# A change to a kernel

A Trainium2 kernel in raw Bass. Each change is traced through the code before it is run; then its result is given, and at the end why.

## The inputs

From the reference program:

~~~python
kernel_name = 'mk_flamingo_gated_d2_seqx_r2_9564f7'
~~~

The reference program's inputs, by name, type and shape:

~~~text
x: float32 [2, 1024, 512]
ctx_512: float32 [2, 2048, 256]
g_xattn: float32 [2]
g_ffn: float32 [2]
L0_xattn_Wk: float32 [512, 512]
L0_xattn_bk: float32 [512]
L0_xattn_Wq: float32 [512, 512]
L0_xattn_bq: float32 [512]
L0_xattn_Wv: float32 [512, 512]
L0_xattn_bv: float32 [512]
L0_xattn_Wck: float32 [256, 512]
L0_xattn_bck: float32 [512]
L0_xattn_Wcq: float32 [512, 512]
L0_xattn_bcq: float32 [512]
L0_xattn_Wcv: float32 [256, 512]
L0_xattn_bcv: float32 [512]
L0_xattn_Wp: float32 [512, 512]
L0_xattn_bp: float32 [512]
L0_ffn_Ws: float32 [512, 8]
L0_ffn_bs: float32 [8]
L0_ffn_W1: float32 [8, 512, 2048]
L0_ffn_b1: float32 [8, 2048]
L0_ffn_W2: float32 [8, 2048, 512]
L0_ffn_b2: float32 [8, 512]
L1_xattn_Wq: float32 [512, 512]
L1_xattn_bq: float32 [512]
L1_xattn_Wk: float32 [256, 512]
L1_xattn_bk: float32 [512]
L1_xattn_Wv: float32 [256, 512]
L1_xattn_bv: float32 [512]
L1_xattn_Wo: float32 [512, 512]
L1_xattn_bo: float32 [512]
L1_ffn_Wr: float32 [512, 8]
L1_ffn_W1: float32 [8, 512, 2048]
L1_ffn_b1: float32 [8, 2048]
L1_ffn_W2: float32 [8, 2048, 512]
L1_ffn_b2: float32 [8, 512]
~~~

## The kernel

This version passes the check below. Parts that the changes do not touch are left out, as marked.

~~~python
from contextlib import ExitStack
import concourse.bass as bass
import numpy as np
from concourse import mybir
F32 = mybir.dt.float32
F32R = mybir.dt.float32r
BF16 = mybir.dt.bfloat16
FP16 = mybir.dt.float16
I32 = mybir.dt.int32
ALU = mybir.AluOpType
ACT = mybir.ActivationFunctionType
AX = mybir.AxisListType
P = 128
B, T, D = 2, 1024, 512
TC, CC = 2048, 256
HEADS, HD = 16, 32
GH = P // HD
NG = HEADS // GH
UNITS = B * NG
BLK = 512
N = B * T
NTILE = N // P
E, F = 8, 2048
FT = F // P
# ... lines 25 to 27 left out
DMA = 16
class Phase:
# ... lines 30 to 34 left out
    def __exit__(self, *what):
        if self.sems and what[0] is None and self.name != "keep":
            numbers = sorted(s.num for s in self.sems)
            runs = [n for n in numbers if n - 1 not in numbers]
            for first, after in zip(runs, runs[1:] + [numbers[-1] + 1]):
                self.nc.all_engine_barrier(
                    sems_to_clear=range(first, max(n for n in numbers if n < after) + 1))
        return self.stack.__exit__(*what)
    def sb(self, name, shape, dtype=F32):
        return self.stack.enter_context(self.nc.sbuf_tensor(f"{self.name}_{name}", shape, dtype))
    def ps(self, name, shape=(P, BLK), dtype=F32):
        return self.stack.enter_context(self.nc.psum_tensor(f"{self.name}_{name}", list(shape), dtype))
    def sem(self, name):
        self.sems.append(self.stack.enter_context(self.nc.semaphore(f"{self.name}_{name}")))
        return self.sems[-1]
def constants(nc, keep, g_xattn, g_ffn):
# ... lines 51 to 56 left out
    with Phase(nc, "const") as ph:
# ... lines 58 to 60 left out
        filled, made, loaded, done, ends = (ph.sem(x) for x in ("filled", "made", "loaded", "done", "ends"))
        with nc.Block() as block:
            @block.sync
            def _(sp):
                sp.dma_start(c["gates"][:, 0:2], g_xattn.partition_broadcast(P)).then_inc(loaded, DMA)
                sp.dma_start(c["gates"][:, 2:4], g_ffn.partition_broadcast(P)).then_inc(loaded, DMA)
# ... lines 67 to 71 left out
                pool.iota(sloti[:, :], pattern=[[1, BLK]], base=0, channel_multiplier=0).then_inc(filled, 1)
                pool.wait_ge(filled, 3)
                pool.affine_select(out=c["ident"][:, :], in_=zero[:, :], compare_op=ALU.not_equal, fill=1.0,
                                   base=0, pattern=[[-1, P]], channel_multiplier=1)
                pool.affine_select(out=tri[:, 0, :], in_=zero[:, :], compare_op=ALU.is_ge, fill=LOW,
                                   base=0, pattern=[[-1, P]], channel_multiplier=1)
                pool.affine_select(out=tri[:, 1, :], in_=zero[:, :], compare_op=ALU.is_ge, fill=LOW,
                                   base=0, pattern=[[1, P]], channel_multiplier=-1)
                pool.affine_select(out=tri[:, 2, :], in_=c["onesf"][:, :], compare_op=ALU.is_gt, fill=0.0,
                                   base=0, pattern=[[1, P]], channel_multiplier=-1).then_inc(made, 1)
            @block.vector
            def _(dve):
                dve.wait_ge(made, 1)
                dve.tensor_copy(c["identr"][:, :], c["ident"][:, :])
                dve.tensor_copy(c["maskq"][:, :], tri[:, 0, :])
                dve.tensor_copy(c["maskk"][:, :], tri[:, 1, :])
                dve.tensor_copy(c["lowerb"][:, :], tri[:, 2, :])
                dve.tensor_copy(c["onesb"][:, :], c["onesf"][:, :])
                dve.tensor_copy(c["slot"][:, :], sloti[:, :]).then_inc(done, 1)
                dve.wait_ge(done, 1)
            @block.scalar
            def _(act):
                act.wait_ge(loaded, 2 * DMA)
                act.activation(c["tanhg"][:, :], c["gates"][:, :], ACT.Tanh).then_inc(ends, 1)
                act.wait_ge(ends, 1)
    return c
def project(nc, name, c, src, tokens, width, norm, rows_out, cols_out):
    C, NT, J = width // P, BLK // P, tokens // BLK
# ... lines 100 to 113 stand in the diff
        rstd = ph.sb("rstd", [P, NT])
        high = ph.sb("high", [P, RING, BLK], F32R)
        lowp = ph.sb("lowp", [P, RING, BLK], F32R)
# ... lines 117 to 167 stand in the diff
                with pool.Fori(1, B * J) as i:
                    pool.wait_ge(x_used, i)
                    pool.sem_inc(x_asked, 1)
                    pool.dma_start(xin[:, :, :], src[bass.ds(i * BLK, BLK), :].rearrange("(t p) d -> p t d", p=P)
# ... lines 172 to 221 stand in the diff
                            op = dve.bn_stats(stats[:, t, :], xin[:, t, :])
                        op.then_inc(chain, 1)
                        dve.wait_ge(chain, i * links + 1)
                        dve.sem_inc(stats_ready, 1)
                        for t in range(NT):
                            op = dve.bn_aggr(mv[:, t, :], stats[:, t, :])
                        op.then_inc(var_ready, 1)
# ... lines 229 to 235 stand in the diff
                        op.then_inc(normed, 1)
                        dve.wait_ge(normed, i + 1)
# ... lines 238 to 251 stand in the diff
                            dve.wait_ge(split_high, i * n_rows + rows)
                            dve.scalar_tensor_tensor(out=lowp[:, s, :], in0=bank[s][:, :],
                                                     scalar=br[:, k // 4, k % 4:k % 4 + 1],
# ... lines 255 to 264 stand in the diff
        self.kind, self.buf, self.keys, self.causal = kind, buf, keys, causal
        self.kb = keys // P
        self.steps = []
        for qb in range(T // BLK):
            n = min(self.kb, (qb + 1) * BLK // P) if causal else self.kb
            whole = qb * BLK // P + 1 if causal else n
            self.steps += [(qb, kb, max(0, kb * P - qb * BLK) if causal else 0, kb == n - 1,
                            n > 4 and (kb == 0 or kb % 2 == 1) and kb < min(n - 2, whole)) for kb in range(n)]
        self.maxima = []
        for qt in range(T // P):
            n = (qt + 1) * P if causal else keys
            self.maxima += [(qt, h, part, min(BLK, n - part * BLK)) for h in range(GH)
                            for part in range((n + BLK - 1) // BLK)]
    def groups(self):
        out = []
        for m, (qt, h, part, _) in enumerate(self.maxima):
            if part % 2:
                out[-1].append(m)
            else:
                out.append([m])
        return out
    def adds(self, n):
        return sum(x[4] and x[1] > 0 for x in self.steps[:n])
    def gathers(self, n):
        return sum(x[4] and x[1] == 0 for x in self.steps[:n])
    def pooled_block(self, s):
        return any(x[4] for x in self.steps if x[0] == self.steps[s][0])
    def first_sum(self, s):
        return all(x[4] for x in self.steps[:s] if x[0] == self.steps[s][0])
def timetable(b_job, a_job, late):
# ... lines 295 to 299 left out
    for s in range(n + 1):
# ... lines 301 to 303 left out
        if s:
            cols, last, pooled = BLK - b_job.steps[s - 1][2], b_job.steps[s - 1][3], b_job.steps[s - 1][4]
            if last and not b_job.first_sum(s - 1) and b_job.pooled_block(s - 1):
# ... lines 307 to 312 left out
    for ahead in range(0, 2000, 50):
        events, done, now, reduced, rows_at = [], 0, 0.0, [0.0, 0.0], None
        for k, place in enumerate(places):
# ... lines 316 to 334 left out
def attention(nc, name, c, jobs, body, repeats, sources, yT, ring=2):
# ... lines 336 to 338 left out
    with Phase(nc, name) as ph:
        KS = {b: ph.sb(f"keys{b}", [P, GH, size[b]], F32R) for b in bufs}
        QS = {b: ph.sb(f"queries{b}", [P, GH, T], F32R) for b in bufs}
        VS = {b: ph.sb(f"values{b}", [P, size[b] // P, P]) for b in bufs}
        RING = ring
        probs = ph.sb("probs", [P, RING, GH, BLK])
        psums = ph.sb("psums", [P, GH, BLK])
        pooled_sum, gathered = ph.sem("pooled_sum"), ph.sem("gathered")
# ... lines 347 to 357 left out
        loaded = {b: ph.sem(f"loaded{b}") for b in bufs}
        (scored, exped, valued, max_ready, max_read, top_ready, row_ready, row_set, normed, y_stored, inverted,
         ones_set, cleared) = (
            ph.sem(x) for x in ("scored", "exped", "valued", "max_ready", "max_read", "top_ready", "row_ready",
                                "row_set", "normed", "y_stored", "inverted", "ones_set", "cleared"))
        group_ready, group_read = ph.sem("group_ready"), ph.sem("group_read")
        drained = ph.sem("drained")
        buffer_free = ph.sem("buffer_free")
# ... lines 366 to 386 left out
        in_body = windows[1:1 + body]
        per = counts(in_body)
        assert per["maxima"] % 2 == 0 and per["steps"] % RING == 0
        for k in range(1, repeats):
            later = windows[1 + k * body:1 + (k + 1) * body]
            assert [x[3] for x in later] == [x[3] for x in in_body]
        def run(eng, emit):
            emit(windows[0], 0, counts([]))
            with eng.Fori(0, repeats) as i:
                for k in range(body):
                    emit(windows[1 + k], i, counts(windows[:1 + k]))
            for k in range(1 + repeats * body, len(windows)):
                before = counts(windows[:k])
                emit(windows[k], repeats, {x: before[x] - repeats * per[x] for x in before})
        def uses(w):
            job = jobs[w]
            k = sum(1 for q in jobs[:w] if q.buf == job.buf)
            r = sum(1 for q in jobs[:body] if q.buf == job.buf)
            return (k, r) if w < repeats * body else (k - repeats * r, r)
        def unit(w):
            r = sum(1 for q in jobs[:body] if q.kind == jobs[w].kind)
            k = sum(1 for q in jobs[:w] if q.kind == jobs[w].kind)
            return (k, r) if w < repeats * body else (k - repeats * r, r)
        with nc.Block() as block:
            @block.sync
            def _(sp):
                def load(w, i, ahead, top_unit=None):
# ... lines 414 to 420 left out
                    for row, half in ((0, 0), (1, 1), (2, 0)):
                        sp.dma_start(KS[job.buf][row * HD:(row + 1) * HD, :, :].bitcast(F32),
                                     keys[bass.ds(u, 1), :, half, :].rearrange("u (h d) n -> (u d) h n", d=HD)
                                     ).then_inc(done, DMA)
                    for row, half in ((0, 0), (1, 0), (2, 1)):
                        sp.dma_start(QS[job.buf][row * HD:(row + 1) * HD, :, :].bitcast(F32),
                                     queries[bass.ds(u, 1), :, half, :].rearrange("u (h d) n -> (u d) h n", d=HD)
                                     ).then_inc(done, DMA)
                    for half in range(2):
                        t = job.kb // 2
                        sp.dma_start(VS[job.buf][:, half * t:(half + 1) * t, :],
                                     values[bass.ds(u, 1), half * t * P:(half + 1) * t * P, :]
                                     .rearrange("u (t p) f -> p (u t) f", p=P)).then_inc(done, DMA)
                sp.sem_inc(row_set, 1)
                sp.sem_inc(y_stored, 1)
                for b in bufs:
                    load(next(w for w, j in enumerate(jobs) if j.buf == b), 0, 0)
                def emit(window, i, n):
# ... lines 439 to 446 left out
                    if b is not None:
                        sp.wait_ge(normed, i * per["qblocks"] + (n["qblocks"] + T // BLK + 1))
                        k, r = unit(w)
                        sp.dma_start(yT[bass.ds(i * r + k, 1), :, :].rearrange("u p n -> (u p) n"), y[:, :]
                                     ).then_inc(y_stored, DMA)
                    later = [q for q in range(w + 1, len(jobs)) if b is not None and jobs[q].buf == b.buf]
                    if later:
                        sp.wait_ge(valued, i * per["steps"] + (n["steps"] + RING + len(b.steps)))
                        ahead = sum(1 for z in jobs[w:later[0]] if z.kind == b.kind)
                        if w < body and (repeats - 1) * body + later[0] >= len(jobs):
                            sp.sem_inc(buffer_free, 1)
# ... lines 458 to 464 left out
            def _(pool):
# ... lines 466 to 468 left out
                pool.sem_inc(pooled_sum, 1)
                def emit(window, i, n):
                    _, b, _, _ = window
                    for s, (qb, kb, n0, last, pooled) in enumerate(b.steps if b else []):
                        if not pooled or kb == 0:
                            continue
# ... lines 475 to 477 left out
                        for pr in range(2):
                            heads = slice(2 * pr, 2 * pr + 2)
# ... lines 480 to 487 left out
            def _(pe):
                pe.sem_inc(valued, RING)
                def emit(window, i, n):
# ... lines 491 to 495 left out
                    def row_scores(out, m):
                        qt, h, part, cols = a.maxima[m]
                        mm = pe.matmul(out[:, 0:cols], QS[a.buf][0:3 * HD, h, qt * P:(qt + 1) * P],
                                       KS[a.buf][0:3 * HD, h, part * BLK:part * BLK + cols],
                                       start=True, stop=True)
                        if a.causal and part * BLK + cols == (qt + 1) * P:
                            mm = pe.matmul(out[:, cols - P:cols], c["identr"][:, :], c["maskq"][:, :],
                                           start=False, stop=True, skip_group_check=True)
                        return mm
                    for event in events:
                        if event[0] == "scores":
# ... lines 507 to 512 left out
                            mm = pe.matmul(sc[pr][:, hh, n0:], KS[b.buf][0:3 * HD + 1, h, kb * P:(kb + 1) * P],
                                           QS[b.buf][0:3 * HD + 1, h, qb * BLK + n0:(qb + 1) * BLK],
                                           start=True, stop=True)
                            if diag:
                                mm = pe.matmul(sc[pr][:, hh, n0:n0 + P], c["identr"][:, :], c["maskk"][:, :],
                                               start=False, stop=True, skip_group_check=True)
                            if hh == 1:
                                mm.then_inc(scored, 1)
# ... lines 521 to 529 left out
                        elif event[0] == "group":
# ... lines 531 to 535 left out
                            for n_bank, m in enumerate(a.groups()[g]):
                                mm = row_scores(sc[g % 2][:, n_bank, :], m)
                            mm.then_inc(group_ready, 1)
# ... lines 539 to 544 left out
                        elif event[0] in ("values", "sums", "gathered sums"):
                            s = event[1]
                            qb, kb, n0, last, pooled = b.steps[s]
                            ones = c["onesf"][:, 0:HD]
                            if event[0] == "values":
# ... lines 550 to 552 left out
                                acc, first = pv, kb == 0
                                right = psums if pooled and kb == 0 else probs[:, (steps + s) % RING]
                            elif event[0] == "sums":
                                acc, first, right = den, b.first_sum(s), probs[:, (steps + s) % RING]
                            else:
                                k = n["adds"] + b.adds(s)
                                pe.wait_ge(pooled_sum, i * (2 * per["adds"]) + (2 * k + 1))
                                acc, first, right = den, False, psums
                            for h in range(GH):
                                left = VS[b.buf][:, kb, h * HD:(h + 1) * HD] if event[0] == "values" else ones
                                start = 0 if event[0] == "gathered sums" else n0
                                mm = pe.matmul(acc[h * HD:(h + 1) * HD, start:], left, right[:, h, start:],
                                               start=first, stop=last and event[0] != "gathered sums",
                                               skip_group_check=True)
                            if event[0] == "gathered sums":
                                mm.then_inc(gathered, 1)
                            elif event[0] == "sums" or pooled:
                                mm.then_inc(valued, 1)
# ... lines 571 to 574 left out
            def _(act):
                act.sem_inc(exped, 2)
                act.sem_inc(gathered, 1)
                def emit(window, i, n):
                    w, b, _, events = window
                    steps = n["steps"]
                    for event in events:
                        if event[0] == "sums" and b.steps[event[1]][3]:
                            s = event[1]
                            q = n["qblocks"] + b.steps[s][0]
                            act.wait_ge(normed, i * per["qblocks"] + (q + 1))
                            act.wait_ge(valued, i * per["steps"] + (steps + s + 1 + RING))
                            act.activation(denom[:, :], den[:, :], ACT.Copy).then_inc(drained, 1)
                        if event[0] != "scores" or event[2] % 2 == 0:
                            continue
# ... lines 590 to 605 left out
            def _(dve):
                dve.sem_inc(max_read, 2)
                dve.sem_inc(drained, 1)
                dve.sem_inc(normed, 1)
# ... lines 610 to 613 left out
                def emit(window, i, n):
                    w, b, a, events = window
                    maxima = n["maxima"]
                    for event in events:
                        if event[0] == "max":
                            qt, h, part, cols = a.maxima[event[1]]
                            item = maxima + event[1]
                            dve.wait_ge(max_ready, i * per["maxima"] + (item + 1))
                            dve.tensor_reduce(parts[a.kind][:, h * (T // P) + qt, part:part + 1],
                                              mx[item % 2][:, 0:cols], AX.X, ALU.max).then_inc(max_read, 1)
                        elif event[0] == "group":
# ... lines 625 to 629 left out
                            for k, m in enumerate(ms):
                                first, width = (m[0], len(m)) if isinstance(m, list) else (m, 1)
                                qt, h, part, cols = a.maxima[first]
                                op = dve.tensor_reduce(parts[a.kind][:, h * (T // P) + qt, part:part + width],
# ... lines 634 to 643 left out
                        elif event[0] == "rows":
# ... lines 645 to 650 left out
                            dve.sem_inc(max_read, ROWS)
                        elif event[0] == "sums" and b.steps[event[1]][3]:
# ... lines 653 to 662 left out
                            dve.tensor_tensor(out, numer[:, :], denom[:, :], ALU.mult).then_inc(normed, 1)
                            dve.wait_ge(normed, i * per["qblocks"] + (q + 2))
                run(dve, emit)
def out_stage(nc, name, c, yT, w_out, b_out, gate, res, dst, xn_dst, w_router, b_router, logits):
    C, NT, J = D // P, BLK // P, T // BLK
    with Phase(nc, name) as ph:
        wo = ph.sb("wo", [P, C, D])
        bo = ph.sb("bo", [P, D])
        wr = ph.sb("wr", [P, C, E])
        br = ph.sb("br", [P, E])
        yin = [ph.sb(f"yin{n}", [P, C, BLK]) for n in range(len(yT))]
        yt = ph.sb("yt", [P, C, BLK]) if len(yT) > 1 else yin[0]
        y_ready = ph.sem("y_ready")
        xres = ph.sb("xres", [P, NT, D])
        xnew = ph.sb("xnew", [P, NT, D])
        tmp = ph.sb("tmp", [P, NT, D])
        xn = ph.sb("xn", [P, NT, D])
        xT = ph.sb("xT", [P, C, BLK])
# ... lines 681 to 684 left out
        bank = [ph.ps(f"bank{n}") for n in range(4)]
        turn = [ph.ps(f"turn{n}") for n in range(2)]
        lg = ph.ps("lg", (P, NT, E))
        (weights, y_in, res_in, used, product, sum_ready, stats_ready, var_ready, std_ready, rstd_ready, xn_ready,
         turned, xT_ready, routed, copied, x_stored, xn_stored, cleared) = (
            ph.sem(x) for x in ("weights", "y_in", "res_in", "used", "product", "sum_ready", "stats_ready",
                                "var_ready", "std_ready", "rstd_ready", "xn_ready", "turned", "xT_ready", "routed",
                                "copied", "x_stored", "xn_stored", "cleared"))
        banks_read = ph.sem("banks_read")
        n_weights = 4 if b_router is not None else 3
        BLOCKS = B * J
        with nc.Block() as block:
            @block.sync
            def _(sp):
                sp.dma_start(wo[:, :, :], w_out.rearrange("(c p) n -> p c n", p=P)).then_inc(weights, DMA)
                sp.dma_start(bo[:, :], b_out.partition_broadcast(P)).then_inc(weights, DMA)
                sp.dma_start(wr[:, :, :], w_router.rearrange("(c p) n -> p c n", p=P)).then_inc(weights, DMA)
                if b_router is not None:
                    sp.dma_start(br[:, :], b_router.partition_broadcast(P)).then_inc(weights, DMA)
                def rows(tensor, i):
                    return tensor[i * BLK:(i + 1) * BLK, :].rearrange("(t p) d -> p t d", p=P)
                for i in range(BLOCKS + 1):
                    if i < BLOCKS:
                        if i > 0:
                            if len(yT) > 1:
                                sp.wait_ge(y_ready, i)
                            else:
                                sp.wait_ge(product, i * NT)
# ... lines 713 to 719 left out
                    if i > 0:
                        sp.wait_ge(sum_ready, i)
                        sp.dma_start(rows(dst, i - 1), xnew[:, :, :]).then_inc(x_stored, DMA)
# ... lines 723 to 727 left out
            def _(pe):
                pe.wait_ge(weights, DMA * n_weights)
                def products(i, first=False):
# ... lines 731 to 736 left out
                    for t in range(NT):
                        for ch in range(C):
                            mm = pe.matmul(bank[t][:, :], yt[:, ch, t * P:(t + 1) * P], wo[:, ch, :],
                                           start=ch == 0, stop=ch == C - 1)
                        mm.then_inc(product, 1)
                def scores(i):
                    pe.wait_ge(xn_ready, i)
                    for ch in range(C):
                        pe.wait_ge(xT_ready, i * C - C + ch + 1)
                        for t in range(NT):
                            mm = pe.transpose(turn[ch % 2][:, t * P:(t + 1) * P], xn[:, t, ch * P:(ch + 1) * P],
                                              c["ident"][:, :])
                        mm.then_inc(turned, 1)
                    pe.wait_ge(xT_ready, i * C + 2)
                    pe.wait_ge(copied, i)
                    for t in range(NT):
                        for ch in range(C):
                            mm = pe.matmul(lg[:, t, :], xT[:, ch, t * P:(t + 1) * P], wr[:, ch, :],
                                           start=ch == 0, stop=ch == C - 1)
                    mm.then_inc(routed, 1)
# ... lines 757 to 762 left out
            def _(act):
                with act.Fori(0, BLOCKS) as i:
                    act.wait_ge(var_ready, i + 1)
                    act.activation(std[:, :], mv[:, :, 1], ACT.Sqrt, bias=c["eps"][:, :]).then_inc(std_ready, 1)
            @block.vector
            def _(dve):
                dve.sem_inc(xT_ready, 2)
                dve.sem_inc(copied, 1)
                if b_router is None:
                    dve.memset(br[:, :], 0.0).then_inc(cleared, 1)
                    dve.wait_ge(cleared, 1)
                dve.wait_ge(weights, DMA * n_weights)
                def add_heads(i, first=False):
                    if len(yT) > 1:
                        dve.wait_ge(y_in, i * (len(yT) * DMA) + len(yT) * DMA)
                        if not first:
                            dve.wait_ge(product, i * NT)
                        dve.tensor_tensor(yt[:, :, :], yin[0][:, :, :], yin[1][:, :, :], ALU.add
                                          ).then_inc(y_ready, 1)
                def add_bias(i):
                    for t in range(NT):
                        dve.wait_ge(product, i * NT + t + 1)
                        op = dve.tensor_tensor(tmp[:, t, :], bank[t][:, :], bo[:, :], ALU.add)
                    op.then_inc(banks_read, 1)
                def residual_and_norm(i, first=False):
# ... lines 788 to 796 left out
                    op.then_inc(stats_ready, 1)
                    dve.wait_ge(stats_ready, i + 1)
                    dve.sem_inc(cleared, 1)
                    for t in range(NT):
                        op = dve.bn_aggr(mv[:, t, :], stats[:, t, :])
                    op.then_inc(var_ready, 1)
                    dve.wait_ge(std_ready, i + 1)
# ... lines 804 to 811 left out
                def copy_turned(i):
                    for ch in range(C):
                        dve.wait_ge(turned, i * C - C + ch + 1)
                        dve.tensor_copy(xT[:, ch, :], turn[ch % 2][:, :]).then_inc(xT_ready, 1)
                    dve.wait_ge(routed, i)
                    dve.tensor_tensor(logits[:, bass.ds(i * NT - NT, NT), :], lg[:, :, :],
                                      br[:, :].unsqueeze(1).to_broadcast([P, NT, E]), ALU.add).then_inc(copied, 1)
# ... lines 819 to 832 left out
def route(nc, name, c, logits, k, gate, index, weight):
# ... lines 834 to 836 left out
    with Phase(nc, name) as ph:
# ... lines 838 to 861 left out
        chain, counted, summed, expd, hot_ready, hot_used, numbered, max_off = (
            ph.sem(x) for x in ("chain", "counted", "summed", "expd", "hot_ready", "hot_used", "numbered", "max_off"))
# ... lines 864 to 867 left out
        with nc.Block() as block:
# ... lines 869 to 878 left out
            def _(pe):
# ... lines 880 to 889 left out
                for e in range(E):
                    pe.wait_ge(hot_ready, e + 1)
                    for st in range(ST):
                        for t in range(NTILE):
                            mm = pe.matmul(lists[:, e, st, :], hot[:, e % 2, t, st * P:(st + 1) * P],
                                           rec[:, t, e, :], start=t == 0, stop=t == NTILE - 1)
                    mm.then_inc(hot_used, 1)
            @block.vector
            def _(dve):
                links = [0]
                def link(op):
                    links[0] += 1
                    op.then_inc(chain, 1)
                    dve.wait_ge(chain, links[0])
# ... lines 904 to 979 left out
def experts(nc, name, c, xn, acc, index, weight, k, w1, b1, w2, b2, gelu):
    ST, C = k // P, D // P
    UP = 2 if ST > 2 else 4
    PART = 4
    HALF = FT // PART
    CHUNKS = 2 * HALF
    RING, GF = 4, 2 * BLK // k
    AHEAD = RING - 1
    TURNS = {HALF + 1: range(0, C // 2), HALF + 2: range(C // 2, C)}
    with Phase(nc, name) as ph:
        raw = ph.sb("raw", [P, RING, PART * BLK])
        wH = ph.sb("wH", [P, RING, PART * BLK], F32R)
        wL = ph.sb("wL", [P, RING, PART * BLK], F32R)
# ... lines 993 to 998 left out
        xH = ph.sb("xH", [P, C, k], F32R)
        xL = ph.sb("xL", [P, C, k], F32R)
# ... lines 1001 to 1008 left out
        turn = [ph.ps(f"turn{n}") for n in range(2)]
        (b1_in, b2_in, b1_turned, b1_ready, idx_ready, turned, x_high, xT_ready, high_made, low_made, raised,
         gelued, h_ready, lowered, summed, down_read, y_ready, out_ready, asked, added) = (
            ph.sem(x) for x in ("b1_in", "b2_in", "b1_turned", "b1_ready", "idx_ready", "turned", "x_high",
                                "xT_ready", "high_made", "low_made", "raised", "gelued", "h_ready", "lowered",
                                "summed", "down_read", "y_ready", "out_ready", "asked", "added"))
        raw_in = [ph.sem(f"raw_in{n}") for n in range(RING)]
        gathered, scattered = (c["keep"].sem(f"{name}_{x}") for x in ("gathered", "scattered"))
# ... lines 1017 to 1024 left out
        with nc.Block() as block:
# ... lines 1026 to 1044 left out
            def _(pool):
# ... lines 1046 to 1055 left out
                def body(e, last):
                    if not last:
                        gather(e + 1)
                    for st in range(ST):
                        pool.wait_ge(y_ready, e * ST + (st + 1))
                        pool.sem_inc(asked, 1)
                        pool.indirect_dma_start(acc, bass.IndirectOffsetOnAxis(ap=idx_out[:, st:st + 1], axis=0),
                                                yo[:, st, :], None, compute_op=ALU.add).then_inc(scattered, DMA)
                        pool.wait_ge(scattered, e * (ST * DMA) + (st + 1) * DMA)
                        pool.sem_inc(added, 1)
# ... lines 1066 to 1068 left out
            def _(pe):
                def turn_tokens(e, chs=range(C)):
                    pe.wait_ge(gathered, e * (ST * DMA) + ST * DMA)
                    for ch in chs:
                        pe.wait_ge(xT_ready, e * C + (ch + 1))
                        for st in range(ST):
                            mm = pe.transpose(turn[ch % 2][:, st * P:(st + 1) * P], xg[:, st, ch * P:(ch + 1) * P],
                                              c["ident"][:, :])
                        mm.then_inc(turned, 1)
                def body(e, last):
                    pe.wait_ge(xT_ready, e * C + (C + 2))
                    for m in range(CHUNKS):
                        pe.wait_ge(low_made, e * CHUNKS + (m + 1 + RING))
                        high, low = wH[:, m % RING, :], wL[:, m % RING, :]
                        if m < HALF:
                            for f in range(PART):
                                ft = m * PART + f
                                pe.wait_ge(gelued, e * FT + (ft + 1))
                                n = 0
                                for ch in range(C):
                                    cols = slice(ch * BLK + f * P, ch * BLK + (f + 1) * P)
                                    for w, x in ((high, xH), (high, xL), (low, xH)):
                                        mm = pe.matmul(up[ft % UP][:, 0:k], w[:, cols], x[:, ch, :],
                                                       start=n == 0, stop=n == 3 * C - 1)
                                        n += 1
                                mm.then_inc(raised, 1)
                            continue
                        if m in TURNS and not last:
                            turn_tokens(e + 1, TURNS[m])
                        pe.wait_ge(h_ready, e * FT + ((m - HALF + 1) * PART + GF))
                        for st in range(ST):
                            if m == HALF:
                                pe.wait_ge(down_read, e * ST + (st + 1))
                            for f in range(PART):
                                ft = (m - HALF) * PART + f
                                cols = slice(f * BLK, (f + 1) * BLK)
                                for n, (h, w) in enumerate(((hH, high), (hH, low), (hL, high))):
                                    mm = pe.matmul(down[st][:, :], h[:, ft, st * P:(st + 1) * P], w[:, cols],
                                                   start=ft == 0 and n == 0, stop=ft == FT - 1 and n == 2)
                            if m == CHUNKS - 1:
                                mm.then_inc(summed, 1)
                        if m < CHUNKS - 1:
                            mm.then_inc(lowered, 1)
# ... lines 1112 to 1117 left out
            def _(act):
# ... lines 1119 to 1121 left out
                def split_high(e, m):
# ... lines 1123 to 1130 left out
                def turned_high(e, chs=range(C)):
                    for ch in chs:
                        act.wait_ge(turned, e * C + (ch + 1))
                        if ch == 0:
                            act.wait_ge(raised, e * FT)
                        act.activation(xH[:, ch, :], turn[ch % 2][:, 0:k], ACT.Copy).then_inc(x_high, 1)
                def body(e, last):
                    for m in range(CHUNKS):
                        if m in TURNS and not last:
                            turned_high(e + 1, TURNS[m])
                        split = ahead(e, m, last)
                        if split[0] is not None:
                            split_high(*split)
                        for ft in range(m * PART, (m + 1) * PART) if m < HALF else ():
                            act.wait_ge(raised, e * FT + (ft + 1))
                            act.wait_ge(h_ready, e * FT + (ft + 1))
                            for out in (hf[:, ft % GF, :], hH[:, ft, :]):
                                op = act.activation(out, up[ft % UP][:, 0:k], gelu,
                                                    bias=b1T[:, bass.ds(e * FT + ft, 1)])
                            op.then_inc(gelued, 1)
# ... lines 1151 to 1156 left out
            def _(dve):
# ... lines 1158 to 1170 left out
                def turned_low(e, chs=range(C)):
                    for ch in chs:
                        dve.wait_ge(x_high, e * C + (ch + 1))
                        dve.tensor_tensor(xL[:, ch, :], turn[ch % 2][:, 0:k], xH[:, ch, :].bitcast(F32),
                                          ALU.subtract).then_inc(xT_ready, 1)
                def body(e, last):
                    for m in range(CHUNKS):
                        if m in TURNS and not last:
                            turned_low(e + 1, TURNS[m])
                        split = ahead(e, m, last)
                        if split[0] is not None:
                            split_low(*split)
                        if m == HALF:
                            dve.wait_ge(added, e * ST + 1)
                            dve.tensor_copy(idx_out[:, :],
                                            index[:, bass.ds(e, 1), :].rearrange("p e s -> p (e s)"))
                            dve.tensor_copy(wgt[:, :], weight[:, bass.ds(e, 1), :].rearrange("p e s -> p (e s)")
                                            ).then_inc(out_ready, 1)
                        for ft in range(m * PART, (m + 1) * PART) if m < HALF else ():
                            dve.wait_ge(gelued, e * FT + (ft + 1 + UP))
                            dve.tensor_tensor(hL[:, ft, :], hf[:, ft % GF, :], hH[:, ft, :].bitcast(F32),
                                              ALU.subtract).then_inc(h_ready, 1)
                        if m == 0 and not last:
                            take_index(e + 1)
                    dve.wait_ge(out_ready, e + 1)
                    dve.wait_ge(b2_in, e * DMA + DMA)
                    for st in range(ST):
                        dve.wait_ge(summed, e * ST + (st + 2))
                        dve.tensor_tensor(tmp[:, st % 2, :], down[st][:, :], b2b[:, :], ALU.add
                                          ).then_inc(down_read, 1)
                        dve.wait_ge(down_read, e * ST + (st + 1 + ST))
                        dve.tensor_scalar(yo[:, st, :], tmp[:, st % 2, :], wgt[:, st:st + 1], None, ALU.mult
                                          ).then_inc(y_ready, 1)
# ... lines 1204 to 1278 left out
~~~

## The check

Each version is built for the chip and then run in the instruction-level simulator with its race detector on. The run must end, and the outputs must be finite and agree with the reference within bounds. A version can fail by a data race, a semaphore race, a deadlock, NaN or inf, wrong values, a read of memory that it has not written, or a refusal by the build. The simulator fills memory that was never written with NaN and refuses most reads of bytes that still belong to an earlier tile.

## Change 1, to the kernel above

~~~diff
--- before.py
+++ after.py
@@ -100,14 +100,17 @@
     units = 4 * (len(rows_out) + len(cols_out))
     n_rows = 4 * len(rows_out)
     RING = 4
+    PAIRS = B * J // 2
+    NORM_AT = 2 if units > 4 else 0
+    TURN_AT = max(units // 2, 3)
     with Phase(nc, name) as ph:
-        wr = [ph.sb(f"wr{n}", [P, C, D]) for n in range(len(rows_out))]
-        wc = [ph.sb(f"wc{n}", [P, C, D]) for n in range(len(cols_out))]
+        raw = ph.sb("raw", [P, 2, C, D])
+        wH, wL = ([ph.sb(f"w{part}{n}", [P, C, D], F32R) for n in range(units // 4)] for part in "HL")
         br = ph.sb("br", [P, max(1, len(rows_out)), 4])
         bc = ph.sb("bc", [P, max(1, len(cols_out)), D])
         xin = ph.sb("xin", [P, NT, width])
         xn = ph.sb("xn", [P, NT, width]) if norm else xin
-        xT = ph.sb("xT", [P, C, BLK])
+        xH, xL = ([ph.sb(f"x{part}{n}", [P, C, BLK], F32R) for n in range(2)] for part in "HL")
         stats = ph.sb("stats", [P, NT, 6])
         mv = ph.sb("mv", [P, NT, 2])
         std = ph.sb("std", [P, NT])
@@ -117,51 +120,58 @@
         vout = ph.sb("vout", [P, RING, BLK])
         bank = [ph.ps(f"bank{n}") for n in range(RING)]
         turn = [ph.ps(f"turn{n}") for n in range(2)]
-        weights, x_used, normed, var_ready, std_ready, turned, xT_ready, product, split_high, evacuated = (
-            ph.sem(x) for x in ("weights", "x_used", "normed", "var_ready", "std_ready", "turned",
-                                "xT_ready", "product", "split_high", "evacuated"))
-        chain, stats_ready = ph.sem("chain"), ph.sem("stats_ready")
-        x_asked = ph.sem("x_asked")
+        (biases, raw_in, w_high, w_low, x_used, normed, var_ready, std_ready, turned, x_high, xT_ready, product,
+         split_high, evacuated, chain, stats_ready, x_asked) = (
+            ph.sem(x) for x in ("biases", "raw_in", "w_high", "w_low", "x_used", "normed", "var_ready",
+                                "std_ready", "turned", "x_high", "xT_ready", "product", "split_high",
+                                "evacuated", "chain", "stats_ready", "x_asked"))
         x_in = c["keep"].sem(f"{name}_x_in")
         stored = [ph.sem(f"stored{n}") for n in range(RING)]
-        n_weights = 2 * (len(rows_out) + len(cols_out))
-        per_slot = units // RING
         stores = [2 if k < n_rows else 1 for k in range(units)]
         before = [sum(stores[q] for q in range(k % RING, k, RING)) for k in range(units)]
         whole = [sum(stores[q] for q in range(s, units, RING)) for s in range(RING)]
         def loop(eng, body):
-            with eng.Fori(0, B) as b:
-                with eng.Fori(0, J) as j:
-                    body(b, j, b * J + j)
+            with eng.Fori(0, PAIRS - 1) as i:
+                for par in range(2):
+                    body(i * 2 + par, par, False)
+            for par in range(2):
+                body(2 * PAIRS - 2 + par, par, par == 1)
         with nc.Block() as block:
             @block.sync
             def _(sp):
-                for n, (w, bias, _) in enumerate(rows_out):
-                    sp.dma_start(wr[n][:, :, :], w.rearrange("(c p) n -> p c n", p=P)).then_inc(weights, DMA)
-                    with nc.allow_non_contiguous_dma(reason="512 biases, once"):
-                        sp.dma_start(br[:, n, :], bias.rearrange("(m p) -> p m", p=P)).then_inc(weights, DMA)
-                for n, (w, bias, _) in enumerate(cols_out):
-                    sp.dma_start(wc[n][:, :, :], w.rearrange("(c p) n -> p c n", p=P)).then_inc(weights, DMA)
-                    sp.dma_start(bc[:, n, :], bias.partition_broadcast(P)).then_inc(weights, DMA)
-                def body(b, j, i):
-                    for k in range(units):
-                        sp.wait_ge(evacuated, i * units + RING + k + 1)
-                        s = k % RING
-                        if k < n_rows:
-                            dst = rows_out[k // 4][2]
-                            for half, part in ((0, high), (1, lowp)):
-                                sp.dma_start(dst[bass.ds(b * NG + k % 4, 1), :, half, bass.ds(j * BLK, BLK)]
-                                             .rearrange("u p n -> (u p) n"),
-                                             part[:, s, :].bitcast(F32)).then_inc(stored[s], DMA)
-                        else:
-                            n, t = (k - n_rows) // 4, k % 4
-                            dst = cols_out[n][2]
-                            sp.dma_start(dst[bass.ds(b * NG, NG), bass.ds(j * BLK + t * P, P), :]
-                                         .rearrange("g p f -> p g f"),
-                                         vout[:, s, :].rearrange("p (g f) -> p g f", f=P)).then_inc(stored[s], DMA)
-                loop(sp, body)
+                sp.sem_inc(x_asked, 1)
                 for s in range(RING):
-                    sp.wait_ge(stored[s], DMA * whole[s] * B * J)
+                    sp.sem_inc(stored[s], 1)
+                for n, (w, bias, _) in enumerate(rows_out + cols_out):
+                    if n >= 2:
+                        sp.wait_ge(w_low, n - 1)
+                    sp.dma_start(raw[:, n % 2, :, :], w.rearrange("(c p) n -> p c n", p=P)).then_inc(raw_in, DMA)
+                    if n < len(rows_out):
+                        with nc.allow_non_contiguous_dma(reason="512 biases, once"):
+                            sp.dma_start(br[:, n, :], bias.rearrange("(m p) -> p m", p=P)).then_inc(biases, DMA)
+                    else:
+                        sp.dma_start(bc[:, n - len(rows_out), :], bias.partition_broadcast(P)).then_inc(biases, DMA)
+                with sp.Fori(0, B) as b:
+                    with sp.Fori(0, J) as j:
+                        i = b * J + j
+                        for k in range(units):
+                            sp.wait_ge(evacuated, i * units + (RING + k + 1))
+                            s = k % RING
+                            if k < n_rows:
+                                dst = rows_out[k // 4][2]
+                                for half, part in ((0, high), (1, lowp)):
+                                    sp.dma_start(dst[bass.ds(b * NG + k % 4, 1), :, half, bass.ds(j * BLK, BLK)]
+                                                 .rearrange("u p n -> (u p) n"),
+                                                 part[:, s, :].bitcast(F32)).then_inc(stored[s], DMA)
+                            else:
+                                n, t = (k - n_rows) // 4, k % 4
+                                dst = cols_out[n][2]
+                                sp.dma_start(dst[bass.ds(b * NG, NG), bass.ds(j * BLK + t * P, P), :]
+                                             .rearrange("g p f -> p g f"),
+                                             vout[:, s, :].rearrange("p (g f) -> p g f", f=P)
+                                             ).then_inc(stored[s], DMA)
+                for s in range(RING):
+                    sp.wait_ge(stored[s], DMA * whole[s] * B * J + 1)
             @block.gpsimd
             def _(pool):
                 pool.dma_start(xin[:, :, :], src[0:BLK, :].rearrange("(t p) d -> p t d", p=P)).then_inc(x_in, DMA)
@@ -172,50 +182,77 @@
                                    ).then_inc(x_in, DMA)
             @block.tensor
             def _(pe):
-                pe.wait_ge(weights, DMA * n_weights)
-                def body(b, j, i):
+                def turn_tokens(i):
                     pe.wait_ge(normed, i + 1)
                     for ch in range(C):
-                        pe.wait_ge(xT_ready, i * C + ch + 1)
+                        pe.wait_ge(xT_ready, i * C + (ch + 1))
                         for t in range(NT):
                             mm = pe.transpose(turn[ch % 2][:, t * P:(t + 1) * P], xn[:, t, ch * P:(ch + 1) * P],
                                               c["ident"][:, :])
                         mm.then_inc(turned, 1)
-                    pe.wait_ge(xT_ready, i * C + C + 2)
+                def body(i, par, last):
+                    pe.wait_ge(xT_ready, i * C + (C + 2))
                     for k in range(units):
-                        pe.wait_ge(evacuated, i * units + k + 1)
-                        out = bank[k % RING]
+                        if k == TURN_AT and not last:
+                            turn_tokens(i + 1)
+                        if k % 4 == 0:
+                            pe.wait_ge(w_low, k // 4 + 1)
+                        pe.wait_ge(evacuated, i * units + (k + 1))
+                        t = k % 4
+                        part = slice(t * P, (t + 1) * P)
+                        n = 0
                         for ch in range(C):
-                            if k < n_rows:
-                                m = k % 4
-                                mm = pe.matmul(out[:, :], wr[k // 4][:, ch, m * P:(m + 1) * P], xT[:, ch, :],
-                                               start=ch == 0, stop=ch == C - 1)
-                            else:
-                                n, t = (k - n_rows) // 4, k % 4
-                                mm = pe.matmul(out[:, :], xT[:, ch, t * P:(t + 1) * P], wc[n][:, ch, :],
-                                               start=ch == 0, stop=ch == C - 1)
+                            for w, x in ((wH, xH), (wH, xL), (wL, xH)):
+                                w, x = w[k // 4][:, ch, :], x[par][:, ch, :]
+                                if k < n_rows:
+                                    w = w[:, part]
+                                    mm = pe.matmul(bank[k % RING][:, :], w, x, start=n == 0, stop=n == 3 * C - 1)
+                                else:
+                                    x = x[:, part]
+                                    mm = pe.matmul(bank[k % RING][:, :], x, w, start=n == 0, stop=n == 3 * C - 1)
+                                n += 1
                         mm.then_inc(product, 1)
+                pe.sem_inc(product, 1)
+                turn_tokens(0)
                 loop(pe, body)
             @block.scalar
             def _(act):
-                act.wait_ge(weights, DMA * n_weights)
-                def body(b, j, i):
+                def deviation(i):
                     if norm:
                         act.wait_ge(var_ready, i + 1)
                         act.activation(std[:, :], mv[:, :, 1], ACT.Sqrt, bias=c["eps"][:, :]).then_inc(std_ready, 1)
-                    for k in range(n_rows):
-                        act.wait_ge(product, i * units + k + 1)
-                        act.wait_ge(stored[k % RING], i * (DMA * whole[k % RING]) + DMA * before[k])
+                def turned_high(i, par, first=False):
+                    for ch in range(C):
+                        act.wait_ge(turned, i * C + (ch + 1))
+                        if not first and ch == 0:
+                            act.wait_ge(product, (i - 1) * units + 1)
+                        act.activation(xH[par][:, ch, :], turn[ch % 2][:, :], ACT.Copy).then_inc(x_high, 1)
+                def body(i, par, last):
+                    for k in range(units):
+                        if k == NORM_AT and not last:
+                            deviation(i + 1)
+                        if k == TURN_AT and not last:
+                            turned_high(i + 1, 1 - par)
+                        if k >= n_rows:
+                            continue
+                        act.wait_ge(product, i * units + (k + 2))
+                        act.wait_ge(stored[k % RING], i * (DMA * whole[k % RING]) + (DMA * before[k] + 1))
                         act.activation(high[:, k % RING, :], bank[k % RING][:, :], ACT.Identity,
                                        bias=br[:, k // 4, k % 4:k % 4 + 1]).then_inc(split_high, 1)
+                deviation(0)
+                for n in range(units // 4):
+                    act.wait_ge(raw_in, DMA * (n + 1))
+                    act.activation(wH[n][:, :, :], raw[:, n % 2, :, :], ACT.Copy).then_inc(w_high, 1)
+                    if n == 0:
+                        turned_high(0, 0, True)
+                act.wait_ge(biases, DMA * (units // 4))
                 loop(act, body)
             @block.vector
             def _(dve):
                 dve.sem_inc(evacuated, RING)
                 dve.sem_inc(xT_ready, 2)
-                dve.wait_ge(weights, DMA * n_weights)
                 links = 2 if norm else 0
-                def body(b, j, i):
+                def prepare(i, first=False):
                     dve.wait_ge(x_in, i * DMA + DMA)
                     if norm:
                         for t in range(NT):
@@ -229,7 +266,8 @@
                         dve.wait_ge(std_ready, i + 1)
                         dve.reciprocal(rstd[:, :], std[:, :]).then_inc(chain, 1)
                         dve.wait_ge(chain, i * links + 2)
-                        dve.wait_ge(turned, i * C)
+                        if not first:
+                            dve.wait_ge(turned, i * C)
                         for t in range(NT):
                             op = dve.tensor_scalar(xn[:, t, :], xin[:, t, :], mv[:, t, 0:1], rstd[:, t:t + 1],
                                                    ALU.subtract, ALU.mult)
@@ -238,14 +276,20 @@
                         dve.sem_inc(x_used, 1)
                     else:
                         dve.sem_inc(normed, 1)
-                    dve.wait_ge(product, i * units)
+                def turned_low(i, par):
                     for ch in range(C):
-                        dve.wait_ge(turned, i * C + ch + 1)
-                        dve.tensor_copy(xT[:, ch, :], turn[ch % 2][:, :]).then_inc(xT_ready, 1)
+                        dve.wait_ge(x_high, i * C + (ch + 1))
+                        dve.tensor_tensor(xL[par][:, ch, :], turn[ch % 2][:, :], xH[par][:, ch, :].bitcast(F32),
+                                          ALU.subtract).then_inc(xT_ready, 1)
                     if not norm:
                         dve.sem_inc(x_used, 1)
+                def body(i, par, last):
                     rows = 0
                     for k in range(units):
+                        if k == NORM_AT and not last:
+                            prepare(i + 1)
+                        if k == TURN_AT and not last:
+                            turned_low(i + 1, 1 - par)
                         s = k % RING
                         if k < n_rows:
                             rows += 1
@@ -255,10 +299,18 @@
                                                      in1=high[:, s, :].bitcast(F32), op0=ALU.add,
                                                      op1=ALU.subtract).then_inc(evacuated, 1)
                         else:
-                            dve.wait_ge(product, i * units + k + 1)
-                            dve.wait_ge(stored[s], i * (DMA * whole[s]) + DMA * before[k])
+                            dve.wait_ge(product, i * units + (k + 2))
+                            dve.wait_ge(stored[s], i * (DMA * whole[s]) + (DMA * before[k] + 1))
                             dve.tensor_tensor(vout[:, s, :], bank[s][:, :], bc[:, (k - n_rows) // 4, :],
                                               ALU.add).then_inc(evacuated, 1)
+                prepare(0, True)
+                for n in range(units // 4):
+                    dve.wait_ge(w_high, n + 1)
+                    dve.tensor_tensor(wL[n][:, :, :], raw[:, n % 2, :, :], wH[n][:, :, :].bitcast(F32),
+                                      ALU.subtract).then_inc(w_low, 1)
+                    if n == 0:
+                        turned_low(0, 0)
+                dve.wait_ge(biases, DMA * (units // 4))
                 loop(dve, body)
 class Job:
     def __init__(self, kind, buf, keys, causal):
~~~

### Trace

1. The diff, hunk by hunk.
- Hunk 1: adds `PAIRS`, `NORM_AT`, `TURN_AT`. `wr`/`wc` give way to `raw` [P, 2, C, D] and the F32R lists `wH`, `wL`; `xT` gives way to two F32R pairs `xH`, `xL`.
- Hunk 2: semaphores `biases`, `raw_in`, `w_high`, `w_low`, `x_high` replace `weights`. `loop` runs blocks in pairs. SP seeds `x_asked` and each `stored[s]` by 1, loads weights into `raw[:, n % 2]`, and keeps its own loop of stores.
- Hunk 3: PE gets `turn_tokens`, three matmuls per chunk and a seed of 1 on `product`. ACT gets `deviation`, `turned_high` and the `wH` copies.
- Hunk 4: the `turned` wait in `prepare` is skipped for the first block.
- Hunk 5: `turned_low` writes `xL` from `turn` and `xH`; `body` calls `prepare(i + 1)` and `turned_low(i + 1, 1 - par)`.
- Hunk 6: the waits on `product` and `stored` grow by 1; a DVE prologue makes `wL`.

2. The calls of `project` are left out, so `units`, `width`, `tokens` and `norm` are not printed per call. With T = 1024, J = 2 and `PAIRS` = 2: `Fori(0, 1)` runs blocks 0 and 1, the tail runs 2 and 3, `last` only on 3. With TC = 2048, J = 4 and `PAIRS` = 4: `Fori(0, 3)` runs 0 to 5, the tail 6 and 7. Every block runs once, and `par` equals the block number mod 2.

3. The weight loads on SP. Weight n goes to `raw[:, n % 2, :, :]` with `.then_inc(raw_in, DMA)`. The only wait before it is `if n >= 2: sp.wait_ge(w_low, n - 1)`. So n = 0 and n = 1 are issued with no wait between them, only a bias DMA, and both raise `raw_in` by 16.

4. The consumer is `act.wait_ge(raw_in, DMA * (n + 1))`, followed by the Copy of `raw[:, n % 2, :, :]` into `wH[n]`. For n = 0 the wait is `raw_in >= 16`. Can that value be met by anything but the load of slot 0? The Trainium skill, "DMA: Bandwidth & Descriptors", states that a DMA's 16 counts come from engines finishing independently, that completion is not first-in first-out per issuing engine, and that with two DMAs in flight on one semaphore the later one's early counts can fill the earlier one's threshold. Here 16 can come from load 0, from load 1, or from 8 and 8. Nothing makes load 1 wait for ACT's first wait.

5. Later trips. For n = 2, SP waits `w_low >= 1`, which says only that DVE finished `wL[0]`. Load 1 may still be in flight when load 2 is issued, so `raw_in >= 32` can also be met by mixed counts of loads 1 and 2. Only the last wait, 16 × (units // 4), is a full total. The removed `weights` waits were all on the full total `DMA * n_weights`. The partial thresholds are new, and they occur in any call with two or more weights, `units >= 8`. The branch `NORM_AT = 2 if units > 4 else 0` and the two slots of `raw` serve such calls. Finding: the wait for 16 on `raw_in` is ambiguous, and the read of `raw[:, 0]` behind it is not proven to follow its load.

6. Reuse of `raw`. Load 2 overwrites slot 0. `w_low >= 1` follows DVE's read of slot 0, which follows `dve.wait_ge(w_high, 1)` and so ACT's read. Load 3 waits `w_low >= 2`, which covers slot 1. That overwrite is ordered after the reads of its slot.

7. Removed `weights` waits. PE now waits `w_low >= k // 4 + 1` at each k % 4 == 0, and `w_low` implies `w_high`, so `wH` and `wL` are written before their first matmul. ACT and DVE wait `biases >= DMA * (units // 4)`, the total of one bias DMA per weight, before `br` or `bc` is read.

8. `stored[s]`. It is seeded by `sp.sem_inc(stored[s], 1)`, and all three waits gain 1. At i = 0, k = 0 the wait is 1, met by the seed alone, since no store is issued before `evacuated >= RING + 1`. With units = 12 and n_rows = 8: `before` is 0, 2, 4 for k = 0, 4, 8 and `whole` is 5, so the waits are 1, 33, 65, then 81. Each is the total issued so far, because the next store on that slot needs the evacuation behind this wait.

9. `product`. Seeded 1, so unit k of block i brings it to i × units + k + 2, the value ACT and DVE wait for. `act.wait_ge(product, (i - 1) * units + 1)` means all units of blocks up to i − 2 are done. Block i − 2 is the last reader of `xH[par]` and `xL[par]`; DVE's write of `xL` follows through `x_high`. The wait closes the overwrite.

10. Banks `turn`. With C = 4 and `xT_ready` seeded 2, PE waits 1, 2, 3, 4 for block 0. Chunk 2 reuses `turn[0]` at `xT_ready >= 3`, after DVE's chunk 0, which came after ACT's Copy by `x_high >= 1`. ACT and DVE therefore never read one bank together, and `xT_ready >= i * C + (C + 2)` covers all of `xH` and `xL` for block i. Each `tensor_tensor` has one PSUM input and one SBUF input, which is legal.

11. Deadlock in the body, units = 8, `NORM_AT` = 2, `TURN_AT` = 4. DVE at k = 2 runs `prepare(i + 1)` and needs `std_ready` from ACT's k = 2, which ACT reaches after k = 0 and 1; those need only `product` and earlier stores. PE at k = 4 needs `normed >= i + 2`, already given. Its chunk 2 needs ACT and DVE at their own k = 4, reached once units 0 to 3 are produced and split. For units = 4, `NORM_AT` = 0 and `TURN_AT` = 3, the same order holds. In the prologue, `turned_high(0, 0, True)` needs `normed >= 1` from `prepare(0, True)` and `turned_low(0, 0)`, which follows `wL[0]`; ACT made `wH[0]` first. No cycle forms.

12. `xin` and `xn`. `prepare(i + 1)` waits `turned >= (i + 1) * C` before rewriting `xn`. Without `norm`, `x_used` rises at the end of `turned_low`, after the last `x_high` wait has shown all transposes done. No printed line waits on `x_asked`.

13. Space, for C = 4 and units = 12, in KiB per partition: `raw` 16, `wH` and `wL` 48, `xin` and `xn` 16, `xH` and `xL` 32, `high`, `lowp`, `vout` 24, `bc` 2, which is 138. The Trainium skill, "SBUF — State Buffer", gives about 208 usable. The `keep` tensors are left out, and the margin is 70 KiB. PSUM stays at 6 banks.

14. Weighing. Steps 6 to 13 close. The open fault is in steps 3 to 5: loads 0 and 1 share `raw_in` while ACT waits for 16, a value different increments can meet. It lies in the prologue of the first call with two weights, before any loop. The ambiguous wait comes before the read of `raw[:, 0]` that it fails to guard, so the data race ranks second. The forecast is a semaphore race on `raw_in`.

Verdict before the run: it fails with a semaphore race (chance of passing: 7 in 100).

### Result

The version failed with a semaphore race.

~~~text
SemaphoreRace: Activation (I-1283) waits for semaphore $106 proj0_raw_in >= 16, which can be met by SP (I-121) (incremented it to 16) and also by SP (I-123) (incremented it to 32): on hardware the wait may pass after either.
~~~

## Trying a fix

Steps 3 to 5 found this fault: `proj0_raw_in` is `raw_in`, Activation's I-1283 is the wait for 16 at n = 0, and SP's I-121 and I-123 are likely weight loads 0 and 1. A repair can give each slot of `raw` its own count.

~~~diff
--- before.py
+++ after.py
@@ -121,10 +121,11 @@
         bank = [ph.ps(f"bank{n}") for n in range(RING)]
         turn = [ph.ps(f"turn{n}") for n in range(2)]
-        (biases, raw_in, w_high, w_low, x_used, normed, var_ready, std_ready, turned, x_high, xT_ready, product,
+        (biases, w_high, w_low, x_used, normed, var_ready, std_ready, turned, x_high, xT_ready, product,
          split_high, evacuated, chain, stats_ready, x_asked) = (
-            ph.sem(x) for x in ("biases", "raw_in", "w_high", "w_low", "x_used", "normed", "var_ready",
+            ph.sem(x) for x in ("biases", "w_high", "w_low", "x_used", "normed", "var_ready",
                                 "std_ready", "turned", "x_high", "xT_ready", "product", "split_high",
                                 "evacuated", "chain", "stats_ready", "x_asked"))
         x_in = c["keep"].sem(f"{name}_x_in")
+        raw_in = [ph.sem(f"raw_in{n}") for n in range(2)]
         stored = [ph.sem(f"stored{n}") for n in range(RING)]
         stores = [2 if k < n_rows else 1 for k in range(units)]
@@ -146,5 +147,6 @@
                     if n >= 2:
                         sp.wait_ge(w_low, n - 1)
-                    sp.dma_start(raw[:, n % 2, :, :], w.rearrange("(c p) n -> p c n", p=P)).then_inc(raw_in, DMA)
+                    sp.dma_start(raw[:, n % 2, :, :], w.rearrange("(c p) n -> p c n", p=P)
+                                 ).then_inc(raw_in[n % 2], DMA)
                     if n < len(rows_out):
                         with nc.allow_non_contiguous_dma(reason="512 biases, once"):
@@ -242,5 +244,5 @@
                 deviation(0)
                 for n in range(units // 4):
-                    act.wait_ge(raw_in, DMA * (n + 1))
+                    act.wait_ge(raw_in[n % 2], DMA * (n // 2 + 1))
                     act.activation(wH[n][:, :, :], raw[:, n % 2, :, :], ACT.Copy).then_inc(w_high, 1)
                     if n == 0:
~~~

Weights 0, 1 and 2 now wait for 16, 16 and 32 on their own slot's semaphore. Load 2 follows `w_low >= 1`, hence `w_high >= 1` and Activation's wait for load 0, so no slot has two loads in flight. `biases` is awaited only at its full total. The patch adds one semaphore and no SBUF. What remains is a fault that the first one hid, in left-out lines or in the new pipeline; the counts recounted there close. Chance of passing: 84 in 100.

The patched version passed the check.

The run confirms that no semaphore race or other fault is left that the check sees; the patched version was not run on a chip. The patch cures the fault: each slot of `raw` has its own count, and loads 0 and 1 may still be in flight together. It adds no wait and gives up no part of the change; its cost is one more semaphore.

## Why change 1 failed

An increment that a wait for at least a count did not count is safe if it is ordered after the wait, or after the increments that the wait counted. Load 1's increments are ordered after neither. The Trainium skill, "DMA: Bandwidth & Descriptors", asks for one semaphore per in-flight slot and reports stale data from this pattern on trn2, so a chip would be exposed too (not run). The earlier kernel was protected by waiting for the full total `DMA * n_weights`.

The trace in hindsight. Steps 3 to 5 decided it, and they hold. Steps 2, 5, 8, 10, 11 and 13 rested on assumed values of `units`, `tokens` and `width`, because the calls of `project` are left out. The message settles step 5's premise: `proj0` has at least two loads on `raw_in`. The second ambiguity in step 5, at the count of 32, is not reported by any run, and the per-slot semaphores remove it from the patched version. Step 11 calls `normed >= i + 2` already given when PE reaches k = 4, which the printed waits do not show: PE may get there before DVE has run `prepare(i + 1)`. Still no cycle forms there, since DVE's k = 2 needs only units 0 and 1 of PE's block i. The last sentence of step 10 does not hold for the `tensor_tensor` that makes `wL`, whose two inputs are both in SBUF. The patched version keeps the waits of steps 6 to 11, and the check raised nothing against them.

To carry over. When a change replaces one wait for the full total of several DMAs by a wait per load, list which DMAs on that semaphore can be in flight at each wait. A threshold below their total is safe only if every increment that it does not count is ordered after the wait, or after the increments that it counts. A semaphore per buffer slot achieves this when no slot has two loads in flight.
